# A change to a kernel

A Trainium2 kernel in raw Bass. Each change is traced through the code before it is run; then its result is given, and at the end why.

## The inputs

The reference program's inputs, by name, type and shape:

~~~text
x: float32 [4, 512, 512]
ctx_1024: float32 [4, 512, 256]
L0_attn_wq: float32 [512, 512]
L0_attn_wk: float32 [512, 512]
L0_attn_wv: float32 [512, 512]
L0_attn_wo: float32 [512, 512]
L0_attn_fq1_w: float32 [32, 32]
L0_attn_fq1_b: float32 [32]
L0_attn_fq2_w: float32 [32, 32]
L0_attn_fq2_b: float32 [32]
L0_attn_fk1_w: float32 [32, 32]
L0_attn_fk1_b: float32 [32]
L0_attn_fk2_w: float32 [32, 32]
L0_attn_fk2_b: float32 [32]
L0_attn_norm_w: float32 [32]
L0_xattn_in_proj_w: float32 [512, 256]
L0_xattn_conv_w: float32 [512, 1, 4]
L0_xattn_conv_b: float32 [512]
L0_xattn_x_proj_w: float32 [48, 512]
L0_xattn_dt_proj_w: float32 [512, 16]
L0_xattn_dt_proj_b: float32 [512]
L0_xattn_A_log: float32 [512, 16]
L0_xattn_D: float32 [512]
L0_ffn_gate_w: float32 [2048, 512]
L0_ffn_gate_b: float32 [2048]
L0_ffn_val_w: float32 [2048, 512]
L0_ffn_val_b: float32 [2048]
L0_ffn_out_w: float32 [512, 2048]
L0_ffn_out_b: float32 [512]
~~~

## The kernel

This version passes the check below. Parts that the changes do not touch are left out, as marked.

~~~python
from contextlib import ExitStack
import concourse.bass as bass
from concourse import mybir
fp32 = mybir.dt.float32
bf16 = mybir.dt.bfloat16
fp8 = mybir.dt.float8e4
ALU = mybir.AluOpType
ACT = mybir.ActivationFunctionType
AX = mybir.AxisListType
P = 128
BATCH, L, D = 4, 512, 512
CTX = 256
HEADS, DK = 16, 32
GROUPS = HEADS * DK // P
HPG = P // DK
TT = L // P
KT = D // P
N = 16
# ... lines 19 to 23 left out
WCH = 24
WPC = WCH // 3
# ... lines 26 to 32 left out
SETUP_V = 20
class Signal:
    def __init__(self, ctx, nc, name, per_row):
        self.sem = ctx.enter_context(nc.semaphore(name))
        self.per_row = per_row
    def at(self, b, n=None):
        return self.sem, b * self.per_row + (self.per_row if n is None else n)
class Banks:
    def __init__(self, ctx, nc, name, count, products):
        self.banks = [ctx.enter_context(nc.psum_tensor(f"{name}{k}", [P, 512], fp32)) for k in range(count)]
# ... lines 43 to 47 left out
    def bank(self, *key):
        return self.banks[self.place[key][0]]
# ... lines 50 to 58 left out
    def full_at(self, b, *key):
        k, r = self.place[key]
        return self.full_sem[k], b * self.per_row[k] + r + 1
# ... lines 62 to 64 left out
    def all_drained_at(self, b, *keys):
        last = {}
        for key in keys:
            k, r = self.place[key]
            last[k] = max(last.get(k, -1), r)
        return [(self.drained_sem[k], b * self.per_row[k] + r + 1) for k, r in last.items()]
# ... lines 71 to 86 left out
def end_products():
    out = [("ms",)] + [("wo", t) for t in range(TT)] + [("yT", t) for t in range(TT)]
    out += [("rT",)] + [("xqT", k) for k in range(KT)]
    for t in range(TT):
        for c in range(HC):
            out += [("G", t, c), ("V", t, c)]
            if t > 1 and c == 0:
                out += [("O", t - 2)]
            if t and c in (1, 2):
                out += [("hT", t - 1, c - 1)]
    return out + [("O", TT - 2), ("hT", TT - 1, 0), ("hT", TT - 1, 1), ("O", TT - 1)]
def decoder_layer(nc, x, ctxT, wqT, wkT, wvT, woT, fmaps, fbias, normw, inT, convw, convb, xpT, dtpT, dtb, alog,
                  dskip, wffn, brow, outb, ident, ident16, id96, causal, headones, rowpick, out):
    ctx = ExitStack()
    with ctx:
        def sb(name, shape, dt=fp32):
            return ctx.enter_context(nc.sbuf_tensor(name, shape, dt))
        def signal(name, per_row):
            return Signal(ctx, nc, name, per_row)
        def once(name):
            return ctx.enter_context(nc.semaphore(name))
# ... lines 108 to 120 left out
        W8 = sb("W8", [P, WCH, 1024], fp8)
        BROW = sb("BROW", [P, HID], bf16)
        RP = sb("RP", [P, TT, 2, 64], bf16)
# ... lines 124 to 126 left out
        IDF = sb("IDF", [P, P])
        IDB = sb("IDB", [P, P], bf16)
# ... lines 129 to 131 left out
        ONES = sb("ONES", [P, P])
# ... lines 133 to 135 left out
        MAGICN = sb("MAGICN", [P, 1])
# ... lines 137 to 144 left out
        YACC = sb("YACC", [P, KT, L])
# ... lines 146 to 148 left out
        X1 = sb("X1", [P, TT, D])
        X2 = sb("X2", [P, TT, D])
        XNT = sb("XNT", [P, KT, L])
        OT = sb("OT", [P, KT, L])
        ARENA = sb("ARENA", [P, 6144])
        DECAY = [DA[0], DA[1], X1, DA[0], OT] + [DA[n % 2] for n in range(5, N)]
        def part(off, n, dt=fp32):
            a = ARENA[:, off:off + n]
            return a if dt == fp32 else a.bitcast(dt)
        QT, KTT, T1, T2, QF, KF = (part(512 * i, 512) for i in range(6))
        KFN = part(3072, 512).rearrange("p (c d) -> p c d", c=TT)
        V = [part(3584 + 512 * i, 512).rearrange("p (c d) -> p c d", c=TT) for i in range(2)]
        ST = [part(4608 + 512 * i, 512) for i in range(2)]
        BCR = ST[0][0:32, :]
        BC2 = ST[1][0:32, 0:L // 2].bitcast(bf16)
        XB = part(2560, 2048).rearrange("p (t d) -> p t d", t=TT)
        Z = part(0, 2048).rearrange("p (t d) -> p t d", t=TT)
        KVB = part(5632, 384).rearrange("p (c d) -> p c d", c=3)
        XQ = part(0, 1024, bf16).rearrange("p (t d) -> p t d", t=TT)
        HQ = part(0, 1024, bf16)
        XQT = part(1024, 1024, bf16).rearrange("p (k t) -> p k t", k=KT)
# ... lines 170 to 175 stand in the diff
        LNV = sb("LNV", [P, TT])
        RSTD = sb("RSTD", [P, TT])
        NMR = sb("NMR", [P, TT])
        AMX = sb("AMX", [P, TT])
        AMC = sb("AMC", [P, TT])
        RIN = sb("RIN", [P, TT])
        SXQ = sb("SXQ", [P, TT])
        SDQ = sb("SDQ", [P, 2, TT])
        RSC = sb("RSC", [P, TT, 2])
        RS2 = sb("RS2", [P, TT, 2])
        RS3 = sb("RS3", [P, TT, 2])
        HAM = sb("HAM", [P, 5, TT])
        SHO = sb("SHO", [P, TT])
        ABS = sb("ABS", [P, WCH])
        ASUM = sb("ASUM", [P, 3])
# ... lines 191 to 197 stand in the diff
        PB = ctx.enter_context(nc.psum_tensor("PB", [P, 512], fp32))
        PC = ctx.enter_context(nc.psum_tensor("PC", [P, 512], fp32))
        w_in = once("w_in")
        w_attn = once("w_attn")
        w_misc = once("w_misc")
        x_loaded = signal("x_loaded", 16)
        xb_loaded = signal("xb_loaded", 16)
        ctx_loaded = signal("ctx_loaded", 16)
# ... lines 206 to 212 stand in the diff
        gsum_full = once("gsum_full")
        gam_step = once("gam_step")
        tap_done = signal("tap_done", KT)
        conv_step = signal("conv_step", KT * (TAPS - 2))
        u_ready = signal("u_ready", KT)
        split_step = signal("split_step", 5)
        bc_parts = signal("bc_parts", 1)
        dt_raw = signal("dt_raw", KT)
        ex_ready = signal("ex_ready", KT)
        series_ready = signal("series_ready", KT)
        ln_ready = signal("ln_ready", KT)
        sp_step = signal("sp_step", 3 * KT)
        dt_ready = signal("dt_ready", KT)
# ... lines 226 to 233 left out
        scan_done = signal("scan_done", N)
# ... lines 235 to 257 left out
        hq_ready = signal("hq_ready", TT)
# ... lines 259 to 261 left out
        def _(sp):
            for dst, src in ((CT[:, :, :], ctxT[0].rearrange("(k p) t -> p k t", p=P)),):
                sp.dma_start(dst, src).then_inc(ctx_loaded.sem, 16)
            for dst, src in ((WIN[:, :, :], inT.rearrange("(k p) n -> p k n", p=P)),
                             (CW[:, :, :], convw), (CB[:, :], convb),
                             (WXP[:, :, :], xpT.rearrange("(k p) n -> p k n", p=P)),
                             (WDT[2 * N:, :], dtpT), (DTB[:, :], dtb), (ACOL[:, :, :], alog), (DSK[:, :], dskip),
                             (ID96[:, :], id96)):
                sp.dma_start(dst, src).then_inc(w_in, 16)
            sp.dma_start(XB, x[0].rearrange("(t p) d -> p t d", p=P)).then_inc(xb_loaded.sem, 16)
            for dst, src in ((IDF[:, :], ident), (IDB[:, :], ident16), (CAUSAL[:, :], causal),
                             (HONES[:, :], headones), (PICK[:, :], rowpick), (FM[:, :, :], fmaps),
                             (FB[:, :], fbias), (NW[:, :], normw), (OUTB[:, :], outb.partition_broadcast(P)),
                             (ARENA[0:64, 0:HID], brow[0].partition_broadcast(64)),
                             (ARENA[64:P, 0:HID], brow[1].partition_broadcast(64))):
# ... lines 277 to 292 stand in the diff
                sp.wait_ge(*o_full.at(b - 1))
                sp.dma_start(XB, x[b].rearrange("(t p) d -> p t d", p=P)).then_inc(xb_loaded.sem, 16)
                sp.wait_ge(*scan_done.at(b, 3))
                sp.dma_start(X1[:, :, :], x[b].rearrange("(t p) d -> p t d", p=P)).then_inc(x_loaded.sem, 16)
                for t in range(TT):
                    sp.wait_ge(*F.drained_at(b - 1, "O", t))
                    sp.dma_start(out[b - 1, t * P:(t + 1) * P, :], X2[:, t, :]).then_inc(out_stored.sem, 16)
            for t in range(TT):
                sp.wait_ge(*F.drained_at(BATCH - 1, "O", t))
                sp.dma_start(out[BATCH - 1, t * P:(t + 1) * P, :], X2[:, t, :]).then_inc(out_stored.sem, 16)
            sp.wait_ge(*out_stored.at(BATCH - 1))
        @block.tensor
        def _(pe):
# ... lines 306 to 310 left out
            def product(ring, b, key, terms, ready=()):
# ... lines 312 to 316 left out
                for n, (o, lhs, rhs, start) in enumerate(terms):
                    last = pe.matmul(o, lhs, rhs, start=start, stop=n == len(terms) - 1)
                last.then_inc(ring.full(*key), 1)
# ... lines 320 to 334 left out
            def normed_T(b, k):
# ... lines 336 to 338 left out
                for t in range(TT):
                    last = pe.transpose(o[:, t * P:(t + 1) * P], XB[:, t, k * P:(k + 1) * P], IDF[:, :])
                last.then_inc(A.full("xnT", k), 1)
# ... lines 342 to 346 left out
            def v(b, g):
                o = A.bank("v", g)
                pe.wait_ge(*A.free_at(b, "v", g))
                for t in range(TT):
                    for k in range(KT):
                        last = pe.matmul(o[:, t * P:(t + 1) * P], XNT[:, k, t * P:(t + 1) * P],
                                         WV[:, k, g * P:(g + 1) * P], start=k == 0, stop=k == KT - 1)
                last.then_inc(A.full("v", g), 1)
            def feature(b, i, g):
                name = ("q1", "q2", "k1", "k2")[i]
                src, of = ((QT, "q"), (KTT, "k"))[i // 2]
                product(A, b, (name, g), over_k(A.bank(name, g)[:, :], [(FM[:, i, :], src)]),
                        [A.drained_at(b, of, g)])
            def keys_T(b, g):
                o = A.bank("kfT", g)
                wait_bank(A.free_at(b, "kfT", g), A.drained_at(b, "k2", g))
                for c in range(TT):
                    last = pe.transpose(o[:, c * P:(c + 1) * P], KF[:, c * P:(c + 1) * P], IDF[:, :])
                last.then_inc(A.full("kfT", g), 1)
            def kv(b, g):
                o = A.bank("kv", g)
                wait_bank(A.free_at(b, "kv", g), A.drained_at(b, "kfT", g), A.drained_at(b, "v", g))
                for c in range(TT - 1):
                    last = pe.matmul(o[:, c * P:(c + 1) * P], KFN[:, c, :], V[g % 2][:, c, :], start=True, stop=True)
                last.then_inc(A.full("kv", g), 1)
            def scores(b, g, h):
                o = A.bank("S", g, h)
                rows = slice(DK * h, DK * (h + 1))
                wait_bank(A.free_at(b, "S", g, h), A.drained_at(b, "k2", g))
                for c in range(TT):
                    last = pe.matmul(o[:, c * P:(c + 1) * P], KF[rows, c * P:(c + 1) * P],
                                     QF[rows, c * P:(c + 1) * P], start=True, stop=True)
                last.then_inc(A.full("S", g, h), 1)
            def attend(b, g, pair):
                o = OBANK
                if pair == 0:
                    pe.wait_ge(*o_drained.at(b, g))
                    pe.wait_ge(*kv_ready.at(b, g + 1))
                    for c in range(1, TT):
                        pe.matmul(o[:, c * P:(c + 1) * P], KVB[:, c - 1, :], QF[:, c * P:(c + 1) * P],
                                  start=c == 1, stop=False, skip_group_check=True)
                heads = (2 * pair, 2 * pair + 1)
                for h in heads:
                    pe.wait_ge(*A.drained_at(b, "S", g, h))
                for c in range(TT):
                    for h in heads:
                        rows = slice(DK * h, DK * (h + 1))
                        last = pe.matmul(o[rows, c * P:(c + 1) * P], V[g % 2][:, c, rows],
                                         ST[h % 2][:, c * P:(c + 1) * P], start=False, stop=True,
                                         skip_group_check=True)
                if pair:
                    last.then_inc(o_full.sem, 1)
            def mean_square(b, g):
                ring, key = (F, ("ms",)) if g == GROUPS - 1 else (A, ("ms", g))
                product(ring, b, key, over_k(ring.bank(*key)[:, :], [(HONES[:, :], OT[:, g, :])]),
                        [sq_ready.at(b, g + 1)])
            def project(b, t):
                product(F, b, ("wo", t), over_k(F.bank("wo", t)[:, :],
                                                [(OT[:, k, t * P:(t + 1) * P], WO[:, k, :]) for k in range(KT)]),
                        [o_drained.at(b)])
            def mixer_T(b, t):
                o = F.bank("yT", t)
                pe.wait_ge(*F.free_at(b, "yT", t))
                pe.wait_ge(*yg_ready.at(b))
                for e in range(KT):
                    last = pe.transpose(o[:, e * P:(e + 1) * P], YACC[:, e, t * P:(t + 1) * P], IDF[:, :])
                last.then_inc(F.full("yT", t), 1)
            def spread_b(b, n):
                pe.wait_ge(*dbu_done.at(b, n))
                if n == 0:
                    pe.wait_ge(*bc_parts.at(b))
                pe.matmul(PB[:, :], ID96[:, n:n + 1].broadcast_to([96, P]), BC3[:, :],
                          start=True, stop=True).then_inc(b_bcast.sem, 1)
# ... lines 420 to 423 left out
            def scales_T(f):
# ... lines 425 to 427 left out
                for t in range(TT):
                    last = pe.transpose(o[:, t * P:(t + 1) * P], RP[:, t, :, :].rearrange("p g r -> p (g r)"),
                                        IDB[:, :])
                last.then_inc(F.full("rT"), 1)
            def rows_T(f, k):
# ... lines 433 to 435 left out
                for t in range(TT):
                    last = pe.transpose(o[:, t * P:(t + 1) * P], XQ[:, t, k * P:(k + 1) * P], IDB[:, :])
                last.then_inc(F.full("xqT", k), 1)
            def hidden(f, t):
# ... lines 440 to 442 left out
                for c in range(HC):
                    for i, m in enumerate(("G", "V")):
                        o = F.bank(m, t, c)[:, :]
                        rows = slice(64 * i, 64 * i + 32)
                        pe.wait_ge(*F.free_at(f, m, t, c))
                        pe.matmul(o, RT[rows, t, :], BROW[rows, c * 512:(c + 1) * 512], start=True, stop=False)
                        for k in range(KT):
                            w = W8[:, WPC * i + 2 * k + c // 2, (c % 2) * 512:(c % 2) * 512 + 512]
                            last = pe.matmul(o, XQT[:, k, t * P:(t + 1) * P], w, start=False, stop=k == KT - 1)
                        last.then_inc(F.full(m, t, c), 1)
# ... lines 453 to 456 left out
            def hidden_T(f, t, j):
                o = F.bank("hT", t, j)[:, :].bitcast(bf16)
                pe.wait_ge(*F.free_at(f, "hT", t, j))
                pe.wait_ge(*hq_ready.at(f, t + 1))
                for k in range(HK // 2):
                    kk = j * HK // 2 + k
                    last = pe.transpose(o[:, k * P:(k + 1) * P], HQ[:, kk * P:(kk + 1) * P], IDB[:, :])
                last.then_inc(F.full("hT", t, j), 1)
            def down(f, t):
                o = F.bank("O", t)[:, :]
                for r in F.all_drained_at(f, ("hT", t, 0), ("hT", t, 1)):
                    pe.wait_ge(*r)
                pe.wait_ge(*F.free_at(f, "O", t))
                pe.matmul(o[:, 0:2], ZROW[:, :], ZROW[:, 0:2], start=True, stop=False,
                          skip_group_check=True)
                for k in range(HK):
                    last = pe.matmul(o, HT[:, k, :], W8[:, 2 * WPC + k // 2, (k % 2) * 512:(k % 2) * 512 + 512],
                                     start=False, stop=k == HK - 1, skip_group_check=True)
                last.then_inc(F.full("O", t), 1)
            def step(b, f):
                new, old = b is not None, f is not None
                def spread(n):
                    if new:
                        spread_b(b, n)
                        spread_c(b, n)
                if new:
# ... lines 483 to 485 left out
                if new:
# ... lines 487 to 490 left out
                if new:
# ... lines 492 to 495 left out
                if new:
# ... lines 497 to 499 left out
                if new:
# ... lines 501 to 503 left out
                if new:
# ... lines 505 to 514 left out
                if new:
                    qk(b, "k", 0)
                    spread_b(b, 1)
                    v(b, 0)
                if old:
                    scales_T(f)
                    for k in range(KT):
                        rows_T(f, k)
                if new:
                    spread_c(b, 1)
                for t in range(TT):
                    if old:
                        hidden(f, t)
                    spread(t + 2)
                if old:
# ... lines 530 to 557 stand in the diff
                    kv(b, g)
                    if more:
                        spread_b(b, n + 2)
                        qk(b, "k", g + 1)
                        spread_c(b, n + 2)
                    attend(b, g, 0)
                    scores(b, g, 2)
                    scores(b, g, 3)
                    if more:
# ... lines 567 to 572 stand in the diff
            step(0, None)
            pe.wait_ge(gam_step, 2)
            with pe.Fori(1, BATCH) as b:
                step(b, b - 1)
            step(None, BATCH - 1)
        @block.scalar
        def _(act):
            def drain(b, ring, key, dst, src):
                act.wait_ge(*ring.full_at(b, *key))
                act.activation(dst, src, ACT.Copy).then_inc(ring.drained(*key), 1)
            def tap(b, e, first):
                act.wait_ge(*A.full_at(b, "xin", e))
                if e == 0 and not first:
                    act.wait_ge(*ysum_done.at(b - 1, N - 1))
                act.activation(U[:, e, :], A.bank("xin", e)[:, :], ACT.Identity, bias=CB[:, e:e + 1],
# ... lines 588 to 591 left out
            def rstd(b, i):
                act.wait_ge(*ln_stats[i].at(b))
                act.activation(LNV[:, :], MV[:, :, 1], ACT.Ln, bias=EPSC[:, :]).then_inc(ln_log[i].sem, 1)
                act.wait_ge(*ln_log[i].at(b))
                act.activation(RSTD[:, :], LNV[:, :], ACT.Exp, scale=-0.5).then_inc(ln_rstd[i].sem, 1)
            def step_size(b, e):
                act.wait_ge(*A.full_at(b, "dt", e))
                if e == 0:
                    act.wait_ge(*ysum_done.at(b, 0))
                act.activation(EX[:, e, :], A.bank("dt", e)[:, :], ACT.Abs, bias=DTB[:, e:e + 1])\
                   .then_inc(dt_raw.sem, 1)
                act.activation(DT[:, e, :], A.bank("dt", e)[:, :], ACT.Relu, bias=DTB[:, e:e + 1])\
# ... lines 604 to 606 left out
            def logs(b, e):
                if e == 0:
                    act.wait_ge(*scan_done.at(b, 0))
                act.wait_ge(*ex_ready.at(b, e + 1))
                act.activation(DU[:, e, :], EX[:, e, :], ACT.Square, bias=SHIFTC[:, :], scale=THIRD_ROOT)\
                   .then_inc(series_ready.sem, 1)
                act.activation(DBU[:, e, :], EX[:, e, :], ACT.Ln, bias=ONEC[:, :]).then_inc(ln_ready.sem, 1)
            def decay(b, n):
                if n == 0:
                    act.wait_ge(*dt_ready.at(b))
                if n == 2:
                    act.wait_ge(*x1_zeroed.at(b))
                elif n == 4:
                    act.wait_ge(*ot_zeroed.at(b))
                else:
                    before = [m for m in range(n) if DECAY[m] is DECAY[n]]
                    act.wait_ge(*scan_done.at(b, before[-1] + 1 if before else 0))
                for e in range(KT):
                    last = act.activation(DECAY[n][:, e, 1:], DT[:, e, 1:], ACT.Exp, scale=ACOL[:, e, n:n + 1])
                last.then_inc(da_ready.sem, 1)
            def values(b, g):
                drain(b, A, ("v", g), V[g % 2].rearrange("p c d -> p (c d)"), A.bank("v", g)[:, :])
            def first_factor(b, g, i):
                name, dst = (("q1", T1), ("k1", T2))[i]
                act.wait_ge(*A.full_at(b, name, g))
                act.activation(dst, A.bank(name, g)[:, :], ACT.Identity, bias=FB[:, 2:3] if i else FBS[:, :],
                               scale=1.0 if i else SCALE).then_inc(A.drained(name, g), 1)
            def square(b, g):
                act.wait_ge(*o_full.at(b, g + 1))
                act.activation(OT[:, g, :], OBANK[:, :], ACT.Square).then_inc(sq_ready.sem, 1)
            def rms(b, g):
                ring, key = (F, ("ms",)) if g == GROUPS - 1 else (A, ("ms", g))
                act.wait_ge(*ring.full_at(b, *key))
                act.activation(OT[:, g, :], ring.bank(*key)[:, :], ACT.Ln, bias=EPSC[:, :], scale=1.0 / DK)\
                   .then_inc(ring.drained(*key), 1)
                act.wait_ge(*ring.drained_at(b, *key))
                act.activation(OT[:, g, :], OT[:, g, :], ACT.Exp, scale=-0.5).then_inc(rms_ready.sem, 1)
            def gate_z(b, t):
                act.wait_ge(*nmr_step.at(b, 1))
                act.activation(Z[:, t, :], X1[:, t, :], ACT.Silu, bias=NMR[:, t:t + 1],
                               scale=RSTD[:, t:t + 1]).then_inc(sz_ready.sem, 1)
            def rows_T(f):
                drain(f, F, ("rT",), RT[:, :, :].rearrange("p t r -> p (t r)"),
                      F.bank("rT")[:, :].bitcast(bf16)[:, 0:TT * P])
                for k in range(KT):
                    drain(f, F, ("xqT", k), XQT[:, k, :], F.bank("xqT", k)[:, :].bitcast(bf16)[:, 0:L])
            def hidden_T(f, t, j):
                half = HK // 2
                drain(f, F, ("hT", t, j), HT[:, j * half:(j + 1) * half, :].rearrange("p k t -> p (k t)"),
                      F.bank("hT", t, j)[:, :].bitcast(bf16)[:, 0:half * P])
            def gate(f, t):
                for c in range(HC):
                    n = t * HC + c
                    act.wait_ge(*F.full_at(f, "G", t, c))
                    if n >= 2:
                        act.wait_ge(*F.drained_at(f, "V", (n - 2) // HC, (n - 2) % HC))
                    act.activation(G[n % 2], F.bank("G", t, c)[:, :], ACT.Silu, scale=SDQ[:, 0, t:t + 1])\
                       .then_inc(F.drained("G", t, c), 1)
                    if t and c in (1, 2):
                        hidden_T(f, t - 1, c - 1)
                act.wait_ge(*h_step.at(f, 6 * (t + 1)))
# ... lines 668 to 682 stand in the diff
                    tap(b, 0, not old)
                if old:
                    rms(f, GROUPS - 1)
                if new:
                    tap(b, 1, not old)
                    tap(b, 2, not old)
                    if old:
                        rstd(b, 0)
                    silu_u(b, 0)
                    tap(b, 3, not old)
                    for e in range(1, KT):
                        silu_u(b, e)
                    drain(b, A, ("xdbl",), XBC[:, :], A.bank("xdbl")[0:2 * N + RANK, :])
# ... lines 696 to 698 left out
                if new:
# ... lines 700 to 704 left out
                if new:
# ... lines 706 to 710 left out
                    for k in range(KT):
                        drain(b, A, ("xnT", k), XNT[:, k, :], A.bank("xnT", k)[:, :])
# ... lines 713 to 716 left out
                if new:
# ... lines 718 to 720 left out
                if new:
# ... lines 722 to 724 left out
                if new:
# ... lines 726 to 729 left out
                if new:
                    decay(b, 4)
                    weights_beside(4, old)
                if old:
                    for t in range(TT):
                        gate(f, t)
                if new:
                    exp_and_log()
                    decay(b, 5)
                    weights_beside(5, old)
                if old:
                    hidden_T(f, TT - 1, 0)
                    hidden_T(f, TT - 1, 1)
                if not new:
                    return
                if not old:
# ... lines 746 to 751 stand in the diff
                decay(b, 6)
                weights_beside(6, old)
# ... lines 754 to 762 stand in the diff
                    if g:
                        rms(b, g - 1)
                    if not more:
                        weights_beside(16, old)
                    drain(b, A, ("kfT", g), KFN.rearrange("p c d -> p (c d)"), A.bank("kfT", g)[:, :])
                    if more:
                        decay(b, n + 2)
                        weights_beside(n + 2, old)
                        drain(b, A, ("k", g + 1), KTT, A.bank("k", g + 1)[:, :])
                        decay(b, n + 3)
                        weights_beside(n + 3, old)
                        values(b, g + 1)
                        decay(b, n + 4)
                        weights_beside(n + 4, old)
# ... lines 777 to 787 stand in the diff
            act.wait_ge(w_in, W_IN)
            exp_and_log()
            act.activation(ACOL[:, :, :], ACOL[:, :, :], ACT.Exp).then_inc(setup_a, 1)
            act.wait_ge(setup_v, 5)
            step(0, None)
            with act.Fori(1, BATCH) as b:
                step(b, b - 1)
            step(None, BATCH - 1)
        @block.gpsimd
        def _(pool):
            def bias(f):
                pool.wait_ge(*xn2_ready.at(f))
                pool.tensor_tensor(X2[:, :, :], X2[:, :, :], OUTB[:, :].unsqueeze(1).broadcast_to([P, TT, D]),
                                   ALU.add).then_inc(bias_added.sem, 1)
            def row(b, f=None):
                pool.wait_ge(*u_ready.at(b))
                if f is not None:
                    pool.wait_ge(*F.full_at(f, "yT", TT - 1))
# ... lines 806 to 808 left out
                for n in range(N):
# ... lines 810 to 814 left out
                    if n == 0 and f is not None:
                        bias(f)
# ... lines 817 to 820 left out
            bias(BATCH - 1)
        @block.vector
        def _(dve):
            def setup():
                done = 0
                def step(ins, hold=True):
                    nonlocal done
                    done += 1
                    ins.then_inc(setup_v, 1)
                    if hold:
                        dve.wait_ge(setup_v, done)
# ... lines 832 to 834 left out
                step(dve.memset(MAGICN[:, :], -MAGIC), False)
                step(dve.memset(SHIFTC[:, :], -0.75 * THIRD_ROOT), False)
                step(dve.memset(ONES[:, :], 1.0), False)
# ... lines 838 to 861 left out
            def sums(b, i, src, t):
                dve.bn_stats(BST[:, t, :], src[:, t, :]).then_inc(ln_stats[i].sem, 1)
# ... lines 864 to 868 left out
            def normed(b, i, src, ready):
                dve.wait_ge(*ln_rstd[i].at(b))
                dst = src if i == 0 else OT
                for t in range(TT):
                    dve.tensor_scalar(dst[:, t, :], src[:, t, :], MV[:, t, 0:1], RSTD[:, t:t + 1],
# ... lines 874 to 915 left out
            def scan(b, n):
# ... lines 917 to 922 left out
                dve.tensor_tensor_scan(flat(HB[n % 2]), flat(DECAY[n]), flat(DBU), 0.0, ALU.mult, ALU.add)\
                   .then_inc(scan_done.sem, 1)
            def outputs_c(b, n):
                dve.wait_ge(*scan_done.at(b, n + 1))
# ... lines 927 to 929 left out
            def feature(b, g, i):
                two, one, bias, t, dst = (("q2", "q1", 1, T1, QF), ("k2", "k1", 3, T2, KF))[i]
                dve.wait_ge(*A.full_at(b, two, g))
                dve.wait_ge(*A.drained_at(b, one, g))
                dve.scalar_tensor_tensor(dst, A.bank(two, g)[:, :], FB[:, bias:bias + 1], t, ALU.add, ALU.mult)\
                   .then_inc(A.drained(two, g), 1)
            def states(b, g):
                dve.wait_ge(*A.full_at(b, "kv", g))
# ... lines 938 to 944 left out
            def masked(b, g, c):
                dve.wait_ge(*A.full_at(b, "S", g, c))
# ... lines 947 to 990 left out
            def gated(f, t, c):
                dve.wait_ge(*F.full_at(f, "V", t, c))
                dve.wait_ge(*F.drained_at(f, "G", t, c))
                dve.scalar_tensor_tensor(H[:, c * 512:(c + 1) * 512], F.bank("V", t, c)[:, :],
                                         SDQ[:, 1, t:t + 1], G[(t * HC + c) % 2], ALU.mult, ALU.mult)\
                   .then_inc(F.drained("V", t, c), 1)
            def largest(f, t, half):
                for r in F.all_drained_at(f, ("V", t, 2 * half), ("V", t, 2 * half + 1)):
# ... lines 999 to 1014 left out
            def quantise_hidden(f, t):
                dve.wait_ge(*hr_ready.at(f, t + 1))
                if t:
                    dve.wait_ge(*F.full_at(f, "hT", t - 1, 1))
                dve.tensor_scalar(HQ, H, -MAGIC, 127.0, ALU.add, ALU.min).then_inc(hq_ready.sem, 1)
            def result(f, t):
                dve.wait_ge(*F.full_at(f, "O", t))
                if t == 0:
                    dve.wait_ge(*bias_added.at(f))
                dve.scalar_tensor_tensor(X2[:, t, :], F.bank("O", t)[:, :], SHO[:, t:t + 1], X2[:, t, :],
                                         ALU.mult, ALU.add).then_inc(F.drained("O", t), 1)
            def absolute_sums():
                dve.wait_ge(abs_done, WCH)
                dve.tensor_reduce(ASUM[:, :], ABS[:, :].rearrange("p (w c) -> p w c", w=3), AX.X, ALU.add)\
                   .then_inc(gam_step, 1)
            def ternary_scales():
                dve.wait_ge(gsum_full, 1)
                dve.tensor_scalar(GAM[:, :], F.banks[0][:, 0:3], 1.0 / (HID * D), 1e-5, ALU.mult, ALU.max)\
                   .then_inc(gam_step, 1)
                dve.wait_ge(gam_step, 2)
                dve.reciprocal(GAI[:, :], GAM[:, :]).then_inc(gam_step, 1)
# ... lines 1036 to 1044 stand in the diff
            def residual(f, t):
                dve.wait_ge(*F.full_at(f, "wo", t))
                if t == 0:
                    dve.wait_ge(*x_loaded.at(f))
                dve.tensor_tensor(X1[:, t, :], F.bank("wo", t)[:, :], X1[:, t, :], ALU.add)\
                   .then_inc(F.drained("wo", t), 1)
            def gate_shift(f):
                dve.wait_ge(*ln_rstd[1].at(f))
                dve.scalar_tensor_tensor(NMR[:, :], MV[:, :, 0], -1.0, RSTD[:, :], ALU.mult, ALU.mult)\
                   .then_inc(nmr_step.sem, 1)
            def gate_mixer(f):
                dve.wait_ge(*sz_ready.at(f))
                dve.wait_ge(*ysum_done.at(f))
                dve.tensor_tensor(YACC[:, :, :], YACC[:, :, :], Z, ALU.mult).then_inc(yg_ready.sem, 1)
            def add_mixer(f, t):
                dve.wait_ge(*F.full_at(f, "yT", t))
                dve.tensor_tensor(X2[:, t, :], F.bank("yT", t)[:, :], X1[:, t, :], ALU.add)\
                   .then_inc(F.drained("yT", t), 1)
            def step(b, f):
                new, old = b is not None, f is not None
                def tile_with_slot(t, n):
                    slot = new and n is not None
                    if old:
                        if t:
                            dve.wait_ge(*hq_ready.at(f, t))
# ... lines 1070 to 1072 left out
                    if old:
                        if t > 1:
                            result(f, t - 2)
# ... lines 1076 to 1087 left out
                if new:
# ... lines 1089 to 1091 left out
                if new:
# ... lines 1093 to 1100 left out
                if new:
# ... lines 1102 to 1104 left out
                if new:
                    normed(b, 0, XB, xn_ready)
                if old:
                    residual(f, 2)
                    for t in range(TT):
# ... lines 1110 to 1112 left out
                        sums(f, 1, X1, t)
                    aggregate(f, 1)
                if new:
# ... lines 1116 to 1119 left out
                if new:
# ... lines 1121 to 1124 left out
                if new:
                    inputs_b(b, 0)
                if old:
                    for t in range(TT):
                        add_mixer(f, t)
                        if t:
                            dve.wait_ge(*F.drained_at(f, "yT", t - 1))
                            sums(f, 2, X2, t - 1)
                    dve.wait_ge(*F.drained_at(f, "yT", TT - 1))
                    sums(f, 2, X2, TT - 1)
                if new:
                    dve.memset(X1[:, :, 0:1], 0.0).then_inc(x1_zeroed.sem, 1)
                if old:
                    aggregate(f, 2)
                if new:
                    scan(b, 0)
                if old:
                    normed(f, 2, X2, xn2_ready)
# ... lines 1143 to 1145 left out
                if new and old:
                    dve.wait_ge(*xq_ready.at(f))
                if new:
# ... lines 1149 to 1151 left out
                if new and old:
                    dve.wait_ge(*bc_parts.at(b))
                tile_with_slot(0, 1)
                if not old:
                    dve.wait_ge(*A.full_at(b, "xnT", KT - 1))
                    more_setup(setup_step)
                for t in range(1, TT):
                    tile_with_slot(t, t + 1)
                if old:
                    result(f, TT - 2)
                if not new:
                    result(f, TT - 1)
                    return
                for g in range(GROUPS):
                    n = 5 + 3 * g
                    more = g + 1 < GROUPS
                    if not more and old:
                        dve.wait_ge(*out_stored.at(f))
                    if g:
                        inputs_b(b, n)
                    scan(b, n)
# ... lines 1173 to 1186 stand in the diff
                        states(b, g)
                        if g:
                            head_norm(b, g - 1)
                        outputs_c(b, n)
                        masked(b, g, 1)
                        weights_beside(n, old)
                        n += 1
                        inputs_b(b, n)
                        masked(b, g, 2)
                        scan(b, n)
                        masked(b, g, 3)
                        outputs_c(b, n)
                    else:
                        head_norm(b, g - 1)
                        masked(b, g, 0)
                        states(b, g)
                        masked(b, g, 1)
                        scan(b, n)
                        masked(b, g, 2)
                        masked(b, g, 3)
                        outputs_c(b, n)
# ... lines 1208 to 1219 stand in the diff
            with dve.Fori(1, BATCH) as b:
                step(b, b - 1)
            step(None, BATCH - 1)
def kernel(**inputs):
    import ml_dtypes
    import numpy as np
    import concourse.bacc as bacc
    from concourse.bass_utils import run_bass_kernel_spmd
    a = {k: np.asarray(v) for k, v in inputs.items()}
    at = {k[8:]: v for k, v in a.items() if k.startswith("L0_attn_")}
    mx = {k[9:]: v for k, v in a.items() if k.startswith("L0_xattn_")}
    ff = {k[7:]: v for k, v in a.items() if k.startswith("L0_ffn_")}
    def columns(v):
        return np.swapaxes(v.reshape(KT, P, *v.shape[1:]), 0, 1)
# ... lines 1234 to 1237 left out
    def up(w):
        return w.T.reshape(KT, P, 2, 1024).transpose(0, 2, 1, 3).reshape(WPC, P, 1024)
    def downwards(w):
        return w.T.reshape(WPC, 2, P, D).transpose(0, 2, 1, 3).reshape(WPC, P, 1024)
    part_of_row = np.arange(P) % 64
    rows = dict(
# ... lines 1244 to 1250 left out
        wffn=np.concatenate([up(ff["gate_w"]), up(ff["val_w"]), downwards(ff["out_w"])], axis=0),
# ... lines 1252 to 1260 left out
    for name, v in rows.items():
# ... lines 1262 to 1267 left out
~~~

## The check

Each version is built for the chip and then run in the instruction-level simulator with its race detector on. The run must end, and the outputs must be finite and agree with the reference within bounds. A version can fail by a data race, a semaphore race, a deadlock, NaN or inf, wrong values, a read of memory that it has not written, or a refusal by the build. The simulator fills memory that was never written with NaN and refuses most reads of bytes that still belong to an earlier tile. The race detector takes semaphore waits and drains, with what follows from them, as order. Queue order serves between TensorE's matmuls and transposes, except in the row-tile case below; on another engine it does not order a compute instruction's write after an earlier compute instruction's read, whatever the distance. It also counts as data races, when nothing orders them, two engines on one PSUM bank and 32-partition quadrant, reads included; two matmuls from different row tiles of one tiling mode into one bank and quadrant; and two Pool instructions in which different Q7 cores both read or both write the same 16 partitions, the cores being counted from each operand's start partition. A wait on an engine's compute instruction covers its earlier compute instructions. Most reads of SBUF or PSUM bytes last written under another tensor's name are refused, padding included.

## Change 1, to the kernel above

~~~diff
--- before.py
+++ after.py
@@ -170,6 +170,10 @@
         G = [part(2048 + 512 * i, 512) for i in range(2)]
         HT = part(3072, 1024, bf16).rearrange("p (k t) -> p k t", k=HK)
         H = part(4096, 2048)
+        w8 = W8[:, :, :].rearrange("p c n -> p (c n)")
+        halves = [a[:, 2 * i:2 * i + 2, :].rearrange("p a b -> p (a b)") for a in (X2, X1) for i in range(2)]
+        ABS_STAGE = [w8[:, 4096 * i:4096 * (i + 1)].bitcast(fp32) for i in range(WCH * 1024 // 4096)] + halves[:2]
+        TERN_STAGE = halves
         FENCE = sb("FENCE", [P, 1])
         BST = sb("BST", [P, TT, 6])
         MV = sb("MV", [P, TT, 2])
@@ -191,7 +195,7 @@
         GAM = sb("GAM", [P, 3])
         GAI = sb("GAI", [P, 3])
         GA127 = sb("GA127", [P, 3])
-        TERN = sb("TERN", [P, 1024], bf16)
+        ABSW = sb("ABSW", [P, 1024], bf16)
         A = Banks(ctx, nc, "bankA", 3, row_products())
         F = Banks(ctx, nc, "bankF", 3, end_products())
         OBANK = F.banks[2]
@@ -206,7 +210,8 @@
         out_stored = signal("out_stored", 16 * TT)
         setup_v = once("setup_v")
         setup_a = once("setup_a")
-        w_stage = [once(f"w_stage{i}") for i in range(2)]
+        w_abs = [once(f"w_abs{i}") for i in range(len(ABS_STAGE))]
+        w_tern = [once(f"w_tern{i}") for i in range(len(TERN_STAGE))]
         abs_done = once("abs_done")
         tern_step = once("tern_step")
         tern_done = once("tern_done")
@@ -277,16 +282,18 @@
                 sp.dma_start(dst, src).then_inc(w_misc, 16)
             for dst, src in ((WQ, wqT), (WK, wkT), (WV, wvT), (WO, woT)):
                 sp.dma_start(dst[:, :, :], src.rearrange("(k p) n -> p k n", p=P)).then_inc(w_attn, 16)
-            for i in range(2 * WCH):
-                if i == WCH:
-                    sp.wait_ge(*scan_done.at(0, 3))
-                    sp.dma_start(X1[:, :, :], x[0].rearrange("(t p) d -> p t d", p=P)).then_inc(x_loaded.sem, 16)
-                if 2 <= i < WCH + 2:
-                    sp.wait_ge(abs_done, i - 1)
-                elif i >= WCH + 2:
-                    sp.wait_ge(tern_done, i - WCH - 1)
-                sp.dma_start(X2[:, 2 * (i % 2):2 * (i % 2) + 2, :].rearrange("p a b -> p (a b)"),
-                             wffn[i % WCH]).then_inc(w_stage[i % 2], 16)
+            for i in range(WCH):
+                if i >= len(ABS_STAGE):
+                    sp.wait_ge(abs_done, i - len(ABS_STAGE) + 1)
+                sp.dma_start(ABS_STAGE[i % len(ABS_STAGE)], wffn[i]).then_inc(w_abs[i % len(ABS_STAGE)], 16)
+            sp.wait_ge(abs_done, WCH)
+            sp.wait_ge(*scan_done.at(0, 3))
+            for i in range(WCH):
+                if i >= len(TERN_STAGE):
+                    sp.wait_ge(tern_done, i - len(TERN_STAGE) + 1)
+                sp.dma_start(TERN_STAGE[i % len(TERN_STAGE)], wffn[i]).then_inc(w_tern[i % len(TERN_STAGE)], 16)
+            sp.wait_ge(tern_done, WCH)
+            sp.dma_start(X1[:, :, :], x[0].rearrange("(t p) d -> p t d", p=P)).then_inc(x_loaded.sem, 16)
             with sp.Fori(1, BATCH) as b:
                 sp.wait_ge(*A.full_at(b - 1, "xin", KT - 1))
                 sp.dma_start(CT[:, :, :], ctxT[b].rearrange("(k p) t -> p k t", p=P)).then_inc(ctx_loaded.sem, 16)
@@ -530,28 +537,30 @@
                     down(f, TT - 2)
                     hidden_T(f, TT - 1, 0)
                     hidden_T(f, TT - 1, 1)
+                if new:
+                    if not old:
+                        pe.wait_ge(setup_v, SETUP_V)
+                    spread_b(b, 6)
+                    for i in range(4):
+                        feature(b, i, 0)
+                if old:
                     down(f, TT - 1)
                 if not new:
                     return
-                if not old:
-                    pe.wait_ge(setup_v, SETUP_V)
                 for g in range(GROUPS):
                     n = 5 + 3 * g
                     more = g + 1 < GROUPS
-                    feature(b, 0, g)
-                    feature(b, 1, g)
-                    spread_b(b, n + 1)
-                    feature(b, 2, g)
-                    feature(b, 3, g)
+                    if g:
+                        feature(b, 0, g)
+                        feature(b, 1, g)
+                        spread_b(b, n + 1)
+                        feature(b, 2, g)
+                        feature(b, 3, g)
                     if more:
                         qk(b, "q", g + 1)
                     if g:
                         mean_square(b, g - 1)
                     spread_c(b, n + 1)
-                    if g == 1 and not old:
-                        pe.wait_ge(gam_step, 1)
-                        pe.matmul(F.banks[0][:, 0:3], ONES[:, :], ASUM[:, :], start=True, stop=True)\
-                          .then_inc(gsum_full, 1)
                     keys_T(b, g)
                     scores(b, g, 0)
                     scores(b, g, 1)
@@ -567,6 +576,10 @@
                         spread_b(b, n + 3)
                         v(b, g + 1)
                     attend(b, g, 1)
+                    if g == 0 and not old:
+                        pe.wait_ge(gam_step, 1)
+                        pe.matmul(F.banks[0][:, 0:3], ONES[:, :], ASUM[:, :], start=True, stop=True)\
+                          .then_inc(gsum_full, 1)
                     if more:
                         spread_c(b, n + 3)
             pe.wait_ge(w_in, W_IN)
@@ -668,15 +681,14 @@
                 act.activation(H, H, ACT.Identity, bias=MAGICC[:, :], scale=HAM[:, 3, t:t + 1])\
                    .then_inc(hr_ready.sem, 1)
             def ternary(j):
-                i = WCH + j
                 act.wait_ge(tern_step, 2 * (j + 1))
-                act.activation(W8[:, j, :], X2[:, 2 * (i % 2):2 * (i % 2) + 2, :].rearrange("p a b -> p (a b)"),
-                               ACT.Identity, bias=MAGICN[:, :], saturate=False).then_inc(tern_done, 1)
+                act.activation(W8[:, j, :], TERN_STAGE[j % len(TERN_STAGE)], ACT.Identity, bias=MAGICN[:, :],
+                               saturate=False).then_inc(tern_done, 1)
             def abs_sums(i):
-                act.wait_ge(w_stage[i % 2], 16 * (i // 2 + 1))
+                act.wait_ge(w_abs[i % len(ABS_STAGE)], 16 * (i // len(ABS_STAGE) + 1))
                 act.wait_ge(abs_done, i)
-                act.activation(TERN[:, :], X2[:, 2 * (i % 2):2 * (i % 2) + 2, :].rearrange("p a b -> p (a b)"),
-                               ACT.Abs, accum_out=ABS[:, i:i + 1]).then_inc(abs_done, 1)
+                act.activation(ABSW[:, :], ABS_STAGE[i % len(ABS_STAGE)], ACT.Abs, accum_out=ABS[:, i:i + 1])\
+                   .then_inc(abs_done, 1)
             def step(b, f):
                 new, old = b is not None, f is not None
                 if new:
@@ -746,6 +758,8 @@
                     act.wait_ge(setup_v, SETUP_V)
                 drain(b, A, ("q", 0), QT, A.bank("q", 0)[:, :])
                 drain(b, A, ("k", 0), KTT, A.bank("k", 0)[:, :])
+                first_factor(b, 0, 0)
+                first_factor(b, 0, 1)
                 if old:
                     act.wait_ge(*F.full_at(f, "O", TT - 1))
                 values(b, 0)
@@ -754,9 +768,9 @@
                 for g in range(GROUPS):
                     n = 5 + 3 * g
                     more = g + 1 < GROUPS
-                    first_factor(b, g, 0)
-                    first_factor(b, g, 1)
                     if g:
+                        first_factor(b, g, 0)
+                        first_factor(b, g, 1)
                         square(b, g - 1)
                     if more:
                         drain(b, A, ("q", g + 1), QT, A.bank("q", g + 1)[:, :])
@@ -777,11 +791,11 @@
                 square(b, GROUPS - 1)
                 weights_beside(17, old)
             def weights_beside(n, old):
-                if not old and 1 < n < 10:
-                    for i in range(3 * (n - 2), 3 * (n - 1)):
+                if not old and 1 < n < 8:
+                    for i in range(4 * (n - 2), 4 * (n - 1)):
                         abs_sums(i)
-                if not old and n > 11:
-                    for j in range(4 * (n - 12), 4 * (n - 11)):
+                if not old and n > 9:
+                    for j in range(3 * (n - 10), 3 * (n - 9)):
                         ternary(j)
             def exp_and_log():
                 act.preload_act_table_set("natural_log_exp_and_others")
@@ -1036,9 +1050,8 @@
                 dve.tensor_scalar(GA127[:, :], GAM[:, :], 1.0 / 127, None, ALU.mult).then_inc(gam_step, 1)
                 dve.wait_ge(gam_step, 4)
             def ternary(j):
-                i, w = WCH + j, j // WPC
-                src = X2[:, 2 * (i % 2):2 * (i % 2) + 2, :].rearrange("p a b -> p (a b)")
-                dve.wait_ge(w_stage[i % 2], 16 * (i // 2 + 1))
+                src, w = TERN_STAGE[j % len(TERN_STAGE)], j // WPC
+                dve.wait_ge(w_tern[j % len(TERN_STAGE)], 16 * (j // len(TERN_STAGE) + 1))
                 dve.tensor_scalar(src, src, GAI[:, w:w + 1], MAGIC, ALU.mult, ALU.add).then_inc(tern_step, 1)
                 dve.wait_ge(tern_step, 2 * j + 1)
                 dve.tensor_scalar(src, src, MAGIC - 1.0, MAGIC + 1.0, ALU.max, ALU.min).then_inc(tern_step, 1)
@@ -1173,14 +1186,16 @@
                     if g:
                         feature(b, g, 0)
                     outputs_c(b, n)
-                    if g == 0 and old:
-                        result(f, TT - 1)
-                    if g == 0:
-                        feature(b, g, 0)
-                    feature(b, g, 1)
+                    if g:
+                        feature(b, g, 1)
                     weights_beside(n, old)
                     n += 1
                     inputs_b(b, n)
+                    if g == 0:
+                        feature(b, g, 0)
+                        feature(b, g, 1)
+                        if old:
+                            result(f, TT - 1)
                     if more:
                         scan(b, n)
                         masked(b, g, 0)
@@ -1208,12 +1223,12 @@
                     weights_beside(n, old)
             def weights_beside(n, old):
                 if not old:
-                    if n == 8:
+                    if n == 6:
                         absolute_sums()
-                    if n == 9:
+                    if n == 7:
                         ternary_scales()
-                    if n > 9:
-                        for j in range(4 * (n - 10), 4 * (n - 9)):
+                    if n > 7:
+                        for j in range(3 * (n - 8), 3 * (n - 7)):
                             ternary(j)
             setup_step = setup()
             step(0, None)
~~~

### Trace

1. Hunks, in order.
 - 170: new views. `w8` is W8 flat. `halves` is X2 halves 0 and 1, then X1 halves 0 and 1. `ABS_STAGE` is W8 slices plus two X2 halves; `TERN_STAGE` is the four halves.
 - 191: `TERN` becomes `ABSW`, same shape and dtype.
 - 206: `w_stage` becomes `w_abs[...]` and `w_tern[...]`, one semaphore per slot.
 - 277: SP's weight loop is split in two, and the x[0] load into X1 moves after the ternary loop.
 - 530: PE moves `spread_b(b, 6)` and the four group-0 features ahead of `down(f, TT - 1)`.
 - 567: the gsum matmul into F.banks[0] moves to the end of group 0.
 - 668: ACT's `ternary` and `abs_sums` use the new slots.
 - 746, 754: ACT's `first_factor(b, 0, 0)` and `(b, 0, 1)` move ahead of `values(b, 0)`.
 - 777: ACT's abs runs at n = 2..7, four each; ternary at n = 10..17, three each.
 - 1036: DVE's `ternary` uses the new slots.
 - 1173: DVE's group-0 features and `result(f, TT - 1)` move after `inputs_b(b, 6)`.
 - 1208: DVE's sums at n = 6, scales at 7, ternary at 8..15.

2. Staging sizes. W8 holds 24 * 1024 = 24576 fp8 bytes per partition. A slice of 4096 bytes viewed as fp32 is 1024 values, which matches a wffn chunk. There are 24576 / 4096 = 6 such slices, plus 2 halves, so 8 slots. A half is 2 * 512 = 1024 fp32. Shapes agree, and each slice starts on a multiple of 4096.

3. Abs loop. Chunk 0 goes to slot 0 (`w_abs[0]` reaches 16). Chunk 8 waits for `abs_done` 1 and brings slot 0 to 32; ACT's abs 8 waits for 16 * (8 // 8 + 1) = 32. Chunk 23, slot 7, waits for `abs_done` 16; ACT waits for 48 there. Only one DMA is in flight per semaphore, so no wait is met early. `abs_sums` also keeps `act.wait_ge(abs_done, i)`, which orders the rewrites of ABSW. ACT calls n = 2..7, giving 4 * 6 = 24 chunks.

4. Does ACT's ternary write of W8 race with the abs reads of the same bytes? ACT waits on `tern_step`. DVE raised that after `w_tern`, whose DMA followed `sp.wait_ge(abs_done, WCH)`. The chain orders them.

5. X1 as staging. `DECAY[2]` is X1, so scan 2 reads it. `sp.wait_ge(*scan_done.at(0, 3))` covers scans 0 to 2 before the first ternary DMA. The x[0] load then follows `sp.wait_ge(tern_done, WCH)`, and `residual` waits for `x_loaded`. Closed.

6. Ternary slots. DVE's j = 4 uses slot 0, whose DMA waits for `tern_done` 1. DVE runs j = 3..5 at n = 9; ACT runs j = 0..2 at n = 10, after `drain` of kfT 1 and `decay(b, 10)`, which needs scan 8. DVE passed scan 8 and the j = 0..2 work before n = 9, so no cycle forms here. At n = 10 DVE needs up to `tern_done` 5, which ACT gives at its n = 11 from j = 3..5. The last counts are 3 * 8 = 24 on both engines.

7. Moved gsum. PE's `pe.wait_ge(gam_step, 1)` follows `attend(b, 0, 1)`, which needs masks 2 and 3. DVE does those after `absolute_sums()` at n = 6 and before scales at n = 7. ACT's `abs_done` 24 comes at its n = 7, after kfT 0. DVE's features and masks 0 and 1 are already past by then. This order is consistent.

8. Moved `first_factor` and the arena. T1 and T2 are columns 1024 to 2048, the same as XQT. ACT waits for q1 and k1 full, and PE issues those after every `hidden`; a wait on an engine's compute instruction covers its earlier compute instructions. QF and KF overlap G; DVE's `hq_ready` after `gated` feeds PE's `hidden_T`, which precedes the features. V[0] overlaps HT, and `values(b, 0)` still follows the wait on O full. The bytes are safe.

9. What does the same move do to the A banks? A has three banks. PE issues `qk(b, "k", 0)` and `v(b, 0)` before `scales_T(f)`. ACT drains q0, k0 and v0 only after the `gate` calls that need PE's later `hidden`. In the version before, `v` waits on `A.free_at(b, "v", g)` ahead of `scales_T`. So q0, k0 and v0 cannot share a bank there, or that version would hang. They fill all three banks: call them a, b, c, with c holding v0.

10. Next A products in PE order are q1, q2, k1, k2 of group 0. `Banks` gets a plain list of keys and a count; the placing lines (43 to 47) and `row_products` are left out. With keys taken in turn, which the three distinct banks fit, q1 takes a, q2 takes b, and k1 takes c, the bank of v0. `free_at` for k1 is then the drain of v0.

11. Run it in `step(0, None)`, after setup.
 - ACT drains q0 and k0, which frees a and b.
 - PE runs q1 in a and q2 in b.
 - ACT's `first_factor(b, 0, 0)` gets q1 full and drains it.
 - PE reaches k1 and waits for bank c, so for v0 drained.
 - ACT's `first_factor(b, 0, 1)` does `act.wait_ge(*A.full_at(b, "k1", 0))`.
 - ACT's `values(b, 0)`, the only drain of v0, stands behind that wait.

 PE waits for ACT and ACT waits for PE. Before the change `values(b, 0)` preceded both factors, so c was free in time.

12. Could another engine break it? v0's drain increment comes only from `drain(b, A, ("v", g), ...)` on ACT. DVE can drain q2 and free b, but that serves k1 only if k1 is not in c. Escape needs q1, q2 and k1 all placed in a and b, which taking turns over three banks does not give. For g > 0 `values(b, g)` still comes in the previous pass, before that group's factors, so only group 0 is hit.

13. Remaining places. PE's `down(f, TT - 1)` now sits behind the features too, and ACT waits for O full after the factors, so in later rows O would be held behind the same stop. DVE's `result(f, TT - 1)` comes before `states`, which leads to `kv_ready`, which `attend` awaits; OBANK is covered.

14. Weighing: the staging rewrite closes by its per-slot semaphores and the `abs_done` and `tern_done` waits. The reorder on ACT forms a cycle between k1's bank and v0's drain, met in the first row on every schedule. An unseen point is the exact placing of keys in banks. The forecast is a deadlock.

Verdict before the run: it deadlocks (chance of passing: 10 in 100).

### Result

The version deadlocked.

~~~text
DeadlockException: Deadlock detected!
simulate(): machine quiescent with 11 timeline(s) still parked — deadlock:
  Core 0: PE waits for ACT, ACT waits for PE.
  The program has branches, so an instruction said to be still to come may never run.
  Core 0: PE is stuck at I-373 (EventSemaphore, just before kernel.py:325): bankA0_drained (Sem103) is 5 and must be >= 6. ACT I-2573 (Activation, kernel.py:645) would add 1, but ACT is stuck at it; 40 more instructions would add to it.
  Core 0: ACT is stuck at I-2573 (Activation, kernel.py:645): bankA0_full (Sem100) is 6 and must be >= 7. PE I-374 (Matmult, kernel.py:325) would add 1, but comes 1 instruction after I-373, where PE is stuck; 39 more instructions would add to it.
  Core 0: DVE is stuck at I-3734 (EventSemaphore, just before kernel.py:948): bankA1_full (Sem101) is 6 and must be >= 7. PE I-377 (Matmult, kernel.py:325) would add 1, but comes 3 instructions after I-373, where PE is stuck; 39 more instructions would add to it.
  Core 0: S
~~~

## Trying a fix

Step 11 found it: bankA0 is c. PE's `bankA0_drained` (5, needs 6) is v0's drain before k1; ACT's `bankA0_full` (6, needs 7) is k1. Step 13's later-row stop also needs mending: v0's drain awaits O, so k1 must follow `down(f, TT - 1)`.

~~~diff
--- before.py
+++ after.py
@@ -542,5 +542,5 @@
                         pe.wait_ge(setup_v, SETUP_V)
                     spread_b(b, 6)
-                    for i in range(4):
+                    for i in range(2):
                         feature(b, i, 0)
                 if old:
@@ -548,4 +548,6 @@
                 if not new:
                     return
+                feature(b, 2, 0)
+                feature(b, 3, 0)
                 for g in range(GROUPS):
                     n = 5 + 3 * g
@@ -760,8 +762,8 @@
                 drain(b, A, ("k", 0), KTT, A.bank("k", 0)[:, :])
                 first_factor(b, 0, 0)
-                first_factor(b, 0, 1)
                 if old:
                     act.wait_ge(*F.full_at(f, "O", TT - 1))
                 values(b, 0)
+                first_factor(b, 0, 1)
                 decay(b, 6)
                 weights_beside(6, old)
~~~

q1 and q2 need only the q0 and k0 drains, so they stay ahead of `down(f, TT - 1)`. O full then releases `values(b, 0)`, whose drain frees bank A0 for k1. The A product order is unchanged, and V[0] is still written after HT's last read. The ternary waits between SP, DVE and ACT close when recounted. The remaining risk is a fault in the staging or a left-out line that the early stop hid, so a pass is likely. Chance of passing: 84 in 100.

The patched version passed the check.

The pass bears out the cycle, and the patch cures it; on a chip it was not run. It gives up a part of the change: k1 and k2 no longer precede `down(f, TT - 1)`. "k1 must follow" holds only while `values(b, 0)` keeps its O wait. That bankA0 is c rests on left-out placing lines, which the counts fit. None of the patch's three hunks was tested alone, and the later-row stop was not seen in a run.

## Why change 1 failed

The rule comes from the code: a bank is refilled only after its last product is drained, and ACT executes its waits in program order. Before the change `values(b, 0)` stood ahead of both factors, and `down(f, TT - 1)` ahead of all four features, so O and then v0's drain came before k1 needed the bank. A chip would hang too, since these semaphore waits are the program's own.

The trace in hindsight. The forecast was right. Steps 9 to 11 decided it, and they hold. Step 10 rested on the left-out placing lines; the counts fit turn-taking. Step 13 named a further hold in later rows, O full waiting behind the same stop; the failing run ended in row 0 and did not reach it. The patched version keeps the O wait and puts k1 after `down(f, TT - 1)`. The failing run does not settle the staging of steps 3 to 7, but the patched version keeps those lines and passed the check.

To carry over. When a drain is moved behind other waits on its engine, list which product next takes the drained PSUM bank and check that no earlier wait on that engine needs that product or work queued behind it, directly or through another engine. If the drain carries a wait of its own, check that what it awaits does not stand behind the refill.
